# A change to a kernel

A Trainium2 kernel in Tile. Each change is traced through the code before it is run; then its result is given, and at the end why.

## The inputs

From the reference program:

~~~python
kernel_name = 'mk_recurrent_d2_jaxref_r4_5bc175'
~~~

The reference program's inputs, by name, type and shape:

~~~text
L0_attn_x: float32 [4, 1024, 256]
L0_attn_Wz: float32 [256, 256]
L0_attn_bz: float32 [256]
L0_attn_Wh: float32 [256, 256]
L0_attn_bh: float32 [256]
L0_ffn_gate_weight: float32 [16, 256]
L0_ffn_e_bias: float32 [16]
L0_ffn_gate_proj: float32 [16, 128, 256]
L0_ffn_up_proj: float32 [16, 128, 256]
L0_ffn_down_proj: float32 [16, 256, 128]
L1_attn_theta: float32 [16, 16]
L1_attn_W_c: float32 [256, 256]
L1_attn_b_c: float32 [256]
L1_ffn_router_w: float32 [16, 256]
L1_ffn_correction_bias: float32 [16]
L1_ffn_gate_w: float32 [16, 256, 64]
L1_ffn_up_w: float32 [16, 256, 64]
L1_ffn_down_w: float32 [16, 64, 256]
L1_ffn_shared_gate_w: float32 [512, 256]
L1_ffn_shared_up_w: float32 [512, 256]
L1_ffn_shared_down_w: float32 [256, 512]
~~~

## The kernel

This version passes the check below.

~~~python
from contextlib import ExitStack
import concourse.bass as bass
from concourse.bass_types import dram_disjoint_views
import concourse.tile as tile
from concourse import mybir
from concourse.masks import make_identity
from concourse._compat import with_exitstack
F32 = mybir.dt.float32
F16 = mybir.dt.float16
I32 = mybir.dt.int32
AF = mybir.ActivationFunctionType
ALU = mybir.AluOpType
AX = mybir.AxisListType
P = 128
B, S, D = 4, 1024, 256
NT = S // P
KC = D // P
TB = 512
NQ = S // TB
NS = TB // P
XB, GB, RB, QB, OB = 5, 3, 3, 3, 3
E, G = 16, 4
TOPK = 4
GROUPS0 = ((0, 1), (2, 3))
QUAD = 4
UNIT1 = 2 * P
I1 = 64
WE = 3 * D
def slot_tiles(n, unit):
    most = (n * TOPK // unit + E - 1) * unit // P
    return -(-most // QUAD) * QUAD
EPS = 1e-5
BIG = 1e30
TWO_PI_NORMED = (6.28125, 0.0019353071795864769)
TWO_PI_ANY = (6.28125, 0.00193500518798828125, 3.0199159819567e-07)
INV_2PI = 0.15915494309189535
MARK = P / 2 + 0.5
MAGIC = 12582912.0
HALF_PI = 1.5707963267948966
@with_exitstack
def two_layer_kernel(
    ctx: ExitStack,
    tc: tile.TileContext,
    x: bass.AP,
    wzh: bass.AP,
    b_zh: bass.AP,
    r0w: bass.AP,
    r0b: bass.AP,
    w0: bass.AP,
    theta: bass.AP,
    wc: bass.AP,
    bc: bass.AP,
    r1w: bass.AP,
    r1b: bass.AP,
    w1: bass.AP,
    gus1w: bass.AP,
    ds1w: bass.AP,
    out: bass.AP,
):
    nc = tc.nc
    const = ctx.enter_context(tc.tile_pool(name="const", bufs=1))
    wpool = ctx.enter_context(tc.tile_pool(name="wpool", bufs=1))
    xpool = ctx.enter_context(tc.tile_pool(name="xpool", bufs=1))
    work = ctx.enter_context(tc.tile_pool(name="work", bufs=2))
    small = ctx.enter_context(tc.tile_pool(name="small", bufs=2))
    psum = ctx.enter_context(tc.tile_pool(name="psum", bufs=2, space=bass.MemoryType.PSUM))
    def bank(tag, bufs):
        return psum.tile([P, 512], F32, tag=tag, name=tag, bufs=bufs)
    def halves(dram, b):
        return dram[b].rearrange("(c p) d -> p c d", p=P)
    def load_half(dram, b, q, tag="x", bufs=XB):
        t = xpool.tile([P, NS, D], F32, tag=tag, name=f"{tag}_half", bufs=bufs)
        nc.sync.dma_start(out=t, in_=halves(dram, b)[:, q * NS : (q + 1) * NS, :])
        return t
    x1 = nc.dram_tensor("x1", (B, S, D), F32).ap()
    r0w_sb = const.tile([P, KC, E], F32, tag="r0w", name="r0w_sb")
    nc.sync.dma_start(out=r0w_sb, in_=r0w)
    r0b_sb = const.tile([P, E], F32, tag="r0b", name="r0b_sb")
    nc.sync.dma_start(out=r0b_sb, in_=r0b.partition_broadcast(P))
    wzh_sb = const.tile([P, KC, 2 * D], F32, tag="wzh", name="wzh_sb")
    nc.sync.dma_start(out=wzh_sb, in_=wzh)
    bzh_sb = const.tile([P, 2 * KC], F32, tag="bzh", name="bzh_sb")
    nc.sync.dma_start(out=bzh_sb, in_=b_zh)
    th_sb = const.tile([P, KC], F32, tag="theta", name="th_sb")
    nc.sync.dma_start(out=th_sb, in_=theta)
    wc_sb = const.tile([P, KC, D], F32, tag="wc", name="wc_sb")
    nc.sync.dma_start(out=wc_sb, in_=wc)
    bc_sb = const.tile([P, D], F32, tag="bc", name="bc_sb")
    nc.sync.dma_start(out=bc_sb, in_=bc.partition_broadcast(P))
    r1w_sb = const.tile([P, KC, E], F32, tag="r1w", name="r1w_sb")
    nc.sync.dma_start(out=r1w_sb, in_=r1w)
    r1b_sb = const.tile([P, E], F32, tag="r1b", name="r1b_sb")
    nc.sync.dma_start(out=r1b_sb, in_=r1b.partition_broadcast(P))
    ident = const.tile([P, P], F32, tag="ident", name="ident")
    make_identity(nc, ident)
    runs = {}
    for n in (G, E):
        m = const.tile([P, 2 * NT, n], F32, tag=f"run{n}", name=f"run{n}")
        nc.gpsimd.memset(m, 1.0)
        nc.gpsimd.memset(m[:, :, 0:1], 0.0)
        runs[n] = m
    ones = const.tile([P, P], F32, tag="ones", name="ones")
    nc.gpsimd.memset(ones, 1.0)
    before_ = const.tile([P, P], F32, tag="before", name="before_")
    nc.gpsimd.memset(before_, 1.0)
    nc.gpsimd.affine_select(
        out=before_, in_=before_, compare_op=ALU.is_gt, fill=0.0, base=0, pattern=[[1, P]], channel_multiplier=-1
    )
    NU = max(slot_tiles(B * S, UNIT1) * P // UNIT1, *(slot_tiles(len(g) * S, P) for g in GROUPS0))
    count0 = const.tile([P, NU], F32, tag="count0", name="count0")
    nc.gpsimd.iota(count0, [[1, NU]], base=0, channel_multiplier=0, allow_small_or_imprecise_dtypes=True)
    half_pi = const.tile([P, 1], F32, tag="half_pi", name="half_pi")
    nc.gpsimd.memset(half_pi, HALF_PI)
    hb_sb = const.tile([P, 2 * KC], F32, tag="hb", name="hb_sb")
    nc.vector.tensor_scalar(hb_sb, bzh_sb, 0.5, None, ALU.mult)
    b21_sb = const.tile([P, 2 * KC], F32, tag="b21", name="b21_sb")
    nc.vector.tensor_scalar(b21_sb, bzh_sb, 2.0, 1.0, ALU.mult, ALU.add)
    half = const.tile([P, 1], F32, tag="half", name="half")
    nc.gpsimd.memset(half, 0.5)
    def cos_reduced(dst, src, tmp, parts):
        nc.vector.tensor_scalar(tmp, src, INV_2PI, MAGIC, ALU.mult, ALU.add)
        nc.vector.tensor_scalar(tmp, tmp, MAGIC, None, ALU.subtract)
        at = src
        for part in parts:
            nc.vector.scalar_tensor_tensor(dst, tmp, -part, at, ALU.mult, ALU.add)
            at = dst
        nc.vector.scalar_tensor_tensor(dst, dst, -1.0, dst, ALU.mult, ALU.max)
    cth_tmp = const.tile([P, KC], F32, tag="cth_tmp", name="cth_tmp")
    cth = const.tile([P, KC], F32, tag="cth", name="cth")
    cos_reduced(cth, th_sb, cth_tmp, TWO_PI_ANY)
    nc.scalar.activation(cth, cth, AF.Sin, bias=half_pi, scale=-1.0)
    def norms(halves_):
        n = len(halves_) * NS
        mv = small.tile([P, n, 2], F32, tag="mv", name="mv", bufs=1)
        for i, t in enumerate(halves_):
            stats = small.tile([P, NS, 6], F32, tag="stats", name="stats")
            for c in range(NS):
                nc.vector.bn_stats(stats[:, c, :], t[:, c, :])
                nc.vector.bn_aggr(mv[:, i * NS + c, :], stats[:, c, :])
        va = small.tile([P, n], F32, tag="va", name="va", bufs=1)
        nc.vector.tensor_scalar(va, mv[:, :, 1], EPS, None, ALU.add)
        y = small.tile([P, n], F32, tag="rstd", name="rstd")
        nc.scalar.activation(y, va, AF.Sqrt)
        nc.vector.reciprocal(y, y)
        t = small.tile([P, n], F32, tag="newton", name="newton", bufs=1)
        nc.vector.tensor_tensor(t, y, y, ALU.mult)
        nc.vector.tensor_tensor(t, t, va, ALU.mult)
        nc.vector.tensor_scalar(t, t, -0.5, 1.5, ALU.mult, ALU.add)
        nc.vector.tensor_tensor(y, y, t, ALU.mult)
        shift = small.tile([P, n], F32, tag="shift", name="shift")
        nc.vector.scalar_tensor_tensor(shift, mv[:, :, 0], -1.0, y, ALU.mult, ALU.mult)
        return [(shift[:, i * NS : (i + 1) * NS], y[:, i * NS : (i + 1) * NS]) for i in range(len(halves_))]
    def norm_transposed(halves_, stat, tag):
        xnT = work.tile([P, KC, S], F32, tag="xnT", name="xnT", bufs=2)
        for q in range(NQ):
            xn = halves_[q]
            shift, rstd = stat[q]
            for s in range(NS):
                nc.scalar.activation(
                    xn[:, s, :], xn[:, s, :], AF.Identity, bias=shift[:, s : s + 1], scale=rstd[:, s : s + 1]
                )
            for kc in range(KC):
                tp = bank(tag, 2)
                for s in range(NS):
                    nc.tensor.transpose(tp[:, s * P : (s + 1) * P], xn[:, s, kc * P : (kc + 1) * P], ident)
                if kc == 0:
                    nc.vector.tensor_copy(xnT[:, kc, q * TB : (q + 1) * TB], tp)
                else:
                    nc.scalar.copy(xnT[:, kc, q * TB : (q + 1) * TB], tp)
        return xnT
    def chosen(v, least, quota, n):
        nt = v.shape[1]
        shape = [P, nt, n]
        flat = "p t n -> p (t n)"
        gt = small.tile(shape, F32, tag=f"gt{n}", name=f"gt{n}", bufs=1)
        nc.vector.tensor_tensor(gt, v, least.to_broadcast(shape), ALU.is_gt)
        eq = small.tile(shape, F32, tag=f"eq{n}", name=f"eq{n}", bufs=1)
        nc.vector.tensor_tensor(eq, v, least.to_broadcast(shape), ALU.is_equal)
        above = small.tile([P, nt, 1], F32, tag="above", name="above", bufs=1)
        nc.vector.tensor_reduce(above, gt, AX.X, ALU.add)
        place = small.tile(shape, F32, tag=f"place{n}", name=f"place{n}", bufs=1)
        nc.vector.tensor_tensor_scan(
            place.rearrange(flat), runs[n][:, 0:nt, :].rearrange(flat), eq.rearrange(flat), 0.0, ALU.mult, ALU.add
        )
        nc.vector.tensor_tensor(place, place, above.to_broadcast(shape), ALU.add)
        nc.vector.scalar_tensor_tensor(
            eq.rearrange(flat), place.rearrange(flat), float(quota), eq.rearrange(flat), ALU.is_le, ALU.mult
        )
        nc.vector.tensor_tensor(gt, gt, eq, ALU.add)
        return gt
    def two_of_four(v, tag):
        m = v.shape[1] // 4
        tt = nc.vector.tensor_tensor
        pair = v.rearrange("p (n two) -> p n two", two=2)
        hi = small.tile([P, 2 * m], F32, tag=f"hi{tag}", name=f"hi{tag}", bufs=1)
        lo = small.tile([P, 2 * m], F32, tag=f"lo{tag}", name=f"lo{tag}", bufs=1)
        tt(hi, pair[:, :, 0], pair[:, :, 1], ALU.max)
        tt(lo, pair[:, :, 0], pair[:, :, 1], ALU.min)
        hi2 = hi.rearrange("p (n two) -> p n two", two=2)
        lo2 = lo.rearrange("p (n two) -> p n two", two=2)
        first = small.tile([P, m], F32, tag=f"first{tag}", name=f"first{tag}", bufs=1)
        second = small.tile([P, m], F32, tag=f"second{tag}", name=f"second{tag}", bufs=1)
        rest = small.tile([P, m], F32, tag=f"rest{tag}", name=f"rest{tag}", bufs=1)
        tt(first, hi2[:, :, 0], hi2[:, :, 1], ALU.max)
        tt(second, hi2[:, :, 0], hi2[:, :, 1], ALU.min)
        tt(rest, lo2[:, :, 0], lo2[:, :, 1], ALU.max)
        tt(second, second, rest, ALU.max)
        return first, second
    def route(xnTs, rw, rb, masked_low, tag):
        nt = len(xnTs) * NT
        shape = [P, nt, E]
        flat = "p t e -> p (t e)"
        lg = bank(tag, 2)
        for i, xnT in enumerate(xnTs):
            for c in range(NT):
                at = (i * NT + c) * E
                for kc in range(KC):
                    nc.tensor.matmul(
                        lg[:, at : at + E],
                        lhsT=xnT[:, kc, c * P : (c + 1) * P],
                        rhs=rw[:, kc, :],
                        start=(kc == 0),
                        stop=(kc == KC - 1),
                    )
        sc = small.tile(shape, F32, tag="sc", name="sc", bufs=1)
        nc.scalar.activation(sc.rearrange(flat), lg[:, 0 : nt * E], AF.Tanh, scale=0.5)
        nc.vector.tensor_scalar(sc, sc, 0.5, 0.5, ALU.mult, ALU.add)
        sb = small.tile(shape, F32, tag="sb", name="sb", bufs=1)
        nc.vector.tensor_tensor(sb, sc, rb.unsqueeze(1).to_broadcast(shape), ALU.add)
        first, second = two_of_four(sb.rearrange(flat), "e")
        gs = small.tile([P, nt, G], F32, tag="gs", name="gs", bufs=1)
        gflat = "p t g -> p (t g)"
        nc.vector.tensor_tensor(gs.rearrange(gflat), first, second, ALU.add)
        _, least = two_of_four(gs.rearrange(gflat), "g")
        gm = chosen(gs, least.unsqueeze(2), 2, G)
        four = [P, nt, G, E // G]
        grouped = "p t (g k) -> p t g k"
        nc.vector.tensor_tensor(
            sb.rearrange(grouped, g=G), sb.rearrange(grouped, g=G), gm.unsqueeze(3).to_broadcast(four), ALU.mult
        )
        if masked_low:
            pen = small.tile([P, nt, G], F32, tag="pen", name="pen", bufs=1)
            nc.vector.tensor_scalar(pen, gm, BIG, -BIG, ALU.mult, ALU.add)
            nc.vector.tensor_tensor(
                sb.rearrange(grouped, g=G), sb.rearrange(grouped, g=G), pen.unsqueeze(3).to_broadcast(four), ALU.add
            )
        top = small.tile([P, nt, 8], F32, tag="top", name="top", bufs=1)
        for c in range(nt):
            nc.vector.max(top[:, c, :], sb[:, c, :])
        em = chosen(sb, top[:, :, 3:4], 4, E)
        nc.vector.tensor_tensor(sc, sc, em, ALU.mult)
        return em, sc
    def normalized(comb):
        nt = comb.shape[1]
        den = small.tile([P, nt, 1], F32, tag="cden", name="cden", bufs=1)
        nc.vector.tensor_reduce(den, comb, AX.X, ALU.add)
        nc.vector.tensor_scalar(den, den, 2.0, 2e-20, ALU.mult, ALU.add)
        nc.vector.reciprocal(den, den)
        nc.vector.tensor_tensor(comb, comb, den.to_broadcast([P, nt, E]), ALU.mult)
        return comb
    def places(em, g, unit, step):
        nt = em.shape[1]
        nu = slot_tiles(nt * P, unit) * P // unit
        shape = [P, nt, E]
        flat = "p t e -> p (t e)"
        inside = bank("tp", 2)
        nc.tensor.matmul(inside[:, 0 : nt * E], lhsT=before_, rhs=em.rearrange(flat), start=True, stop=True)
        total = bank("tp", 2)
        nc.tensor.matmul(total[:, 0 : nt * E], lhsT=ones, rhs=em.rearrange(flat), start=True, stop=True)
        in_tile = total[:, 0 : nt * E].rearrange("p (t e) -> p t e", e=E)
        tot = small.tile([P, E, nt], F32, tag=f"eq{E}", name="tot", bufs=1)
        nc.vector.tensor_copy(tot.rearrange("p e t -> p t e"), in_tile)
        upto = small.tile([P, E, nt], F32, tag=f"place{E}", name="upto", bufs=1)
        nc.vector.tensor_tensor_scan(
            upto.rearrange("p e t -> p (e t)"),
            ones[:, 0:1].to_broadcast([P, E * nt]),
            tot.rearrange("p e t -> p (e t)"),
            0.0,
            ALU.mult,
            ALU.add,
        )
        ends = small.tile([P, E + 1], F32, tag="ends", name="ends", bufs=1)
        nc.vector.memset(ends[:, 0:1], 0.0)
        nc.vector.tensor_copy(ends[:, 1 : E + 1], upto[:, :, nt - 1])
        tiles = small.tile([P, E], F32, tag="tiles", name="tiles", bufs=1)
        nc.vector.tensor_tensor(tiles, ends[:, 1 : E + 1], ends[:, 0:E], ALU.subtract)
        nc.vector.tensor_scalar(tiles, tiles, 1.0 / unit, 0.5 - 0.5 / unit, ALU.mult, ALU.add)
        nc.vector.tensor_scalar(tiles, tiles, MAGIC, None, ALU.add)
        nc.vector.tensor_scalar(tiles, tiles, MAGIC, None, ALU.subtract)
        last = small.tile([P, E], F32, tag="last", name="last", bufs=1)
        nc.vector.tensor_tensor_scan(last, ones[:, 0:E], tiles, 0.0, ALU.mult, ALU.add)
        base = small.tile([P, E, 1], F32, tag="base", name="base", bufs=1)
        nc.vector.tensor_tensor(base[:, :, 0], last, tiles, ALU.subtract)
        nc.vector.tensor_scalar(base, base, float(unit), MARK, ALU.mult, ALU.add)
        nc.vector.tensor_tensor(base[:, :, 0], base[:, :, 0], ends[:, 0:E], ALU.subtract)
        nc.vector.tensor_tensor(upto, upto, tot, ALU.subtract)
        nc.vector.tensor_tensor(upto, upto, base.to_broadcast([P, E, nt]), ALU.add)
        pos = small.tile(shape, F32, tag=f"eq{E}", name="pos", bufs=1)
        nc.vector.tensor_tensor(
            pos, inside[:, 0 : nt * E].rearrange("p (t e) -> p t e", e=E), upto.rearrange("p e t -> p t e"), ALU.add
        )
        nc.vector.tensor_tensor(em, pos, em, ALU.mult)
        pos = em
        top = small.tile([P, nt, 8], F32, tag="slot", name="slot", bufs=1)
        for c in range(nt):
            nc.vector.max(top[:, c, :], pos[:, c, :])
        mark = top[:, :, 0:TOPK]
        rest = small.tile([P, nt, TOPK], F32, tag="ptile", name="ptile", bufs=1)
        nc.vector.tensor_scalar(rest, mark, 1.0 / P, MAGIC, ALU.mult, ALU.add)
        nc.vector.tensor_scalar(rest, rest, MAGIC, 1.0 - QUAD * P, ALU.subtract, ALU.mult)
        nc.vector.scalar_tensor_tensor(rest, mark, float(QUAD), rest, ALU.mult, ALU.add)
        quad = small.tile([P, nt, TOPK], F32, tag="pin", name="pin", bufs=1)
        nc.vector.tensor_scalar(quad, mark, 1.0 / (QUAD * P), 0.5 / QUAD - 0.75, ALU.mult, ALU.add)
        nc.vector.tensor_scalar(quad, quad, MAGIC, None, ALU.add)
        nc.vector.tensor_scalar(quad, quad, MAGIC, float(QUAD * P - QUAD), ALU.subtract, ALU.mult)
        row = small.tile([P, nt, TOPK], I32, tag=f"row{g}", name="row", bufs=1)
        nc.vector.scalar_tensor_tensor(row, quad, QUAD * P - 1.0 - QUAD * MARK, rest, ALU.add, ALU.add)
        expert = small.tile([1, nu, 1], F32, tag="expert", name="expert", bufs=1)
        for t in range(0, nu, 16):
            n = min(16, nu - t)
            done = small.tile([1, n, E], F32, tag="wide", name="done")
            nc.vector.tensor_tensor(
                done,
                last[0:1, :].unsqueeze(1).to_broadcast([1, n, E]),
                count0[0:1, t : t + n].unsqueeze(2).to_broadcast([1, n, E]),
                ALU.is_le,
            )
            nc.vector.tensor_reduce(expert[:, t : t + n, :], done, AX.X, ALU.add)
        of_unit = small.tile([1, nu], I32, tag=f"of_unit{g}", name="of_unit", bufs=1)
        nc.vector.tensor_scalar(of_unit, expert[:, :, 0], float(E - 1), float(step), ALU.min, ALU.mult)
        return row, top, of_unit
    def weights_by_slot(comb, top, pos, g):
        nt = comb.shape[1]
        w = small.tile([P, nt, TOPK], F32, tag=f"wk{g}", name="wk", bufs=1)
        for i in range(0, nt, NS):
            ts = slice(i, i + NS)
            shape = [P, NS, TOPK, E]
            hit = small.tile(shape, F32, tag="wide", name="hit")
            nc.vector.tensor_tensor(
                hit,
                pos[:, ts, :].unsqueeze(2).to_broadcast(shape),
                top[:, ts, 0:TOPK].unsqueeze(3).to_broadcast(shape),
                ALU.is_equal,
            )
            nc.vector.tensor_tensor(hit, hit, comb[:, ts, :].unsqueeze(2).to_broadcast(shape), ALU.mult)
            nc.vector.tensor_reduce(w[:, ts, :].unsqueeze(3), hit, AX.X, ALU.add)
        return w
    def twice_silu(dst, t, v):
        nc.scalar.activation(t, v, AF.Tanh, scale=0.5)
        nc.vector.scalar_tensor_tensor(dst, t, 1.0, v, ALU.add, ALU.mult)
    def offset(table, engine, u, cache, most):
        if u not in cache:
            n = min(8, table.shape[1] - u)
            _, values = nc.values_load_multi_w_load_instructions(
                table[0:1, u : u + n],
                engines=[engine],
                min_val=0,
                max_val=most,
                skip_runtime_bounds_check_because="the kernel holds it to the last expert's",
            )
            for i, v in enumerate(values):
                cache[u + i] = v
        return cache[u]
    G1 = len(GROUPS0)
    NSLOT = [slot_tiles(len(s) * S, P) for s in GROUPS0] + [slot_tiles(B * S, UNIT1)]
    rows_in = [nc.dram_tensor(f"rows_in{g}", (n * P, D), F32).ap() for g, n in enumerate(NSLOT)]
    rows_out = [nc.dram_tensor(f"rows_out{g}", (n * P, D), F32).ap() for g, n in enumerate(NSLOT)]
    hidden_rows = nc.dram_tensor("hidden_rows", (B, S, D), F32).ap()
    def by_quads(rows):
        return rows.rearrange("(n p i) d -> n p i d", p=P, i=QUAD)
    def gru(xnT, b):
        hT = work.tile([P, KC, S], F32, tag="big_a", name="hT", bufs=2)
        for q in range(NQ):
            cols = slice(q * TB, (q + 1) * TB)
            for c in range(KC):
                pk, pp = bank("mm", 2), bank("mm", 2)
                for ps, c0 in ((pk, c * P), (pp, D + c * P)):
                    for kc in range(KC):
                        nc.tensor.matmul(
                            ps,
                            lhsT=wzh_sb[:, kc, c0 : c0 + P],
                            rhs=xnT[:, kc, cols],
                            start=(kc == 0),
                            stop=(kc == KC - 1),
                        )
                co = work.tile([P, TB], F32, tag="sg", name="co", bufs=4)
                tg = work.tile([P, TB], F32, tag="act", name="tg", bufs=4)
                v1 = work.tile([P, TB], F32, tag="sg", name="v1", bufs=4)
                nc.scalar.activation(co, pk, AF.Tanh, bias=hb_sb[:, c : c + 1], scale=0.5)
                nc.scalar.activation(tg, pp, AF.Tanh, bias=hb_sb[:, KC + c : KC + c + 1], scale=0.5)
                nc.scalar.activation(v1, pp, AF.Identity, bias=b21_sb[:, KC + c : KC + c + 1], scale=2.0)
                nc.scalar.activation(co, co, AF.Identity, bias=half, scale=-0.5)
                nc.vector.scalar_tensor_tensor(tg, tg, 1.0, v1, ALU.add, ALU.max)
                nc.vector.scalar_tensor_tensor(tg, co, 1.0, tg, ALU.subtract, ALU.mult)
                before = -1.0 if q == 0 else hT[:, c, q * TB - 1 : q * TB]
                nc.vector.tensor_tensor_scan(hT[:, c, cols], co, tg, before, ALU.mult, ALU.add)
            hr = work.tile([P, NS, D], F32, tag="o", name="hr", bufs=OB)
            for s0 in range(0, NS, 2):
                tp = bank("tp", 2)
                for s in (s0, s0 + 1):
                    t = q * NS + s
                    for kc in range(KC):
                        at = (s - s0) * D + kc * P
                        nc.tensor.transpose(tp[:, at : at + P], hT[:, kc, t * P : (t + 1) * P], ident)
                nc.scalar.copy(hr[:, s0 : s0 + 2, :].rearrange("p s d -> p (s d)"), tp)
            nc.scalar.dma_start(out=halves(hidden_rows, b)[:, q * NS : (q + 1) * NS, :], in_=hr)
    def dispatch(g, tokens, row):
        n = len(tokens) * NS * TOPK
        views = dram_disjoint_views(rows_in[g], n)
        for i in range(n):
            c, k = divmod(i, TOPK)
            nc.gpsimd.indirect_dma_start(
                out=views[i],
                out_offset=bass.IndirectOffsetOnAxis(ap=row[:, c, k : k + 1], axis=0),
                in_=tokens[c // NS][:, c % NS, :],
                in_offset=None,
            )
    def experts0(g, of_tile):
        ns = of_tile.shape[1]
        per = QUAD // 2
        offsets, loaded, made = {}, {}, {}
        expert = lambda t: offset(of_tile, mybir.EngineType.PE, t, offsets, (E - 1) * WE)
        def turn(j):
            if j % per == 0:
                xs = work.tile([P, QUAD, D], F32, tag="q", name="xs", bufs=QB)
                nc.scalar.dma_start(out=xs, in_=by_quads(rows_in[g])[j // per])
                loaded[j // per] = xs
            xs = loaded[j // per]
            tp = bank("tp", 2)
            for i in range(2):
                for kc in range(KC):
                    at = (i * KC + kc) * P
                    nc.tensor.transpose(
                        tp[:, at : at + P], xs[:, j % per * 2 + i, kc * P : (kc + 1) * P], ident
                    )
            xT = work.tile([P, 2, KC, P], F32, tag="act", name="xT", bufs=4)
            nc.scalar.copy(xT.rearrange("p i k t -> p (i k t)"), tp)
            return xT
        def hidden(j, xT):
            ps = bank("gu", 2)
            for i in range(2):
                off = expert(2 * j + i)
                for kc in range(KC):
                    nc.tensor.matmul(
                        ps[:, i * D : (i + 1) * D],
                        lhsT=xT[:, i, kc, :],
                        rhs=w0_sb[:, bass.ds(off + kc * D, D)],
                        start=(kc == 0),
                        stop=(kc == KC - 1),
                    )
            gu = ps.rearrange("p (i w h) -> p i w h", i=2, w=2)
            sg = work.tile([P, 2, P], F32, tag="sg", name="sg0", bufs=4)
            h = work.tile([P, 2, P], F32, tag="act", name="h0", bufs=4)
            twice_silu(h, sg, gu[:, :, 0, :])
            nc.vector.tensor_tensor(h, h, gu[:, :, 1, :], ALU.mult)
            return h
        def turn_hidden(h):
            tp = bank("tp", 2)
            for i in range(2):
                nc.tensor.transpose(tp[:, i * P : (i + 1) * P], h[:, i, :], ident)
            hT = work.tile([P, 2, P], F32, tag="sg", name="hT0", bufs=4)
            nc.vector.tensor_copy(hT.rearrange("p i t -> p (i t)"), tp[:, 0 : 2 * P])
            return hT
        def down(j, hT):
            ps = bank("acc", 2)
            for i in range(2):
                nc.tensor.matmul(
                    ps[:, i * D : (i + 1) * D],
                    lhsT=hT[:, i, :],
                    rhs=w0_sb[:, bass.ds(expert(2 * j + i) + 2 * D, D)],
                    start=True,
                    stop=True,
                )
            if j % per == 0:
                made[j // per] = work.tile([P, QUAD, D], F32, tag="o", name="o", bufs=OB)
            o = made[j // per]
            to = o[:, j % per * 2 : j % per * 2 + 2, :].rearrange("p i d -> p (i d)")
            if j % per == per - 1:
                nc.scalar.copy(to, ps)
                nc.scalar.dma_start(out=by_quads(rows_out[g])[j // per], in_=o)
            else:
                nc.vector.tensor_copy(to, ps)
        n = ns // 2
        xT, h, hT = {}, {}, {}
        for j in range(-2, n + 1):
            if j + 2 < n:
                xT[j + 2] = turn(j + 2)
            if 0 <= j + 1 < n:
                h[j + 1] = hidden(j + 1, xT.pop(j + 1))
            if 0 <= j < n:
                hT[j] = turn_hidden(h.pop(j))
            if 0 <= j - 1:
                down(j - 1, hT.pop(j - 1))
            yield
    def gathered(r, g, row, c):
        for k in range(TOPK):
            nc.gpsimd.indirect_dma_start(
                out=r[:, k, :],
                out_offset=None,
                in_=rows_out[g],
                in_offset=bass.IndirectOffsetOnAxis(ap=row[:, c, k : k + 1], axis=0),
            )
    def silu_twice_rows(y):
        for s in range(0, NS, 2):
            t = work.tile([P, 2, D], F32, tag="t", name="t", bufs=1)
            twice_silu(y[:, s : s + 2, :], t, y[:, s : s + 2, :])
    def gated0(g, i, b, row, w):
        for q in range(NQ):
            xs = load_half(x, b, q, "g", GB)
            hr = load_half(hidden_rows, b, q, "g", GB)
            y = work.tile([P, NS, D], F32, tag="y", name="y", bufs=2)
            for s in range(NS):
                c = i * NT + q * NS + s
                r = work.tile([P, TOPK, D], F32, tag="r", name="r", bufs=RB)
                gathered(r, g, row, c)
                nc.scalar.activation(y[:, s, :], r[:, 0, :], AF.Identity, scale=w[:, c, 0:1])
                for k in range(1, TOPK):
                    nc.vector.scalar_tensor_tensor(
                        y[:, s, :], r[:, k, :], w[:, c, k : k + 1], y[:, s, :], ALU.mult, ALU.add
                    )
            silu_twice_rows(y)
            nc.vector.scalar_tensor_tensor(y, y, -0.25, hr, ALU.mult, ALU.mult)
            nc.vector.tensor_tensor(xs, xs, y, ALU.add)
            nc.sync.dma_start(out=halves(x1, b)[:, q * NS : (q + 1) * NS, :], in_=xs)
    def prep0(g):
        hs = {b: [load_half(x, b, q) for q in range(NQ)] for b in GROUPS0[g]}
        xnTs = [norm_transposed(hs[b], norms(hs[b]), "tp") for b in GROUPS0[g]]
        em, comb = route(xnTs, r0w_sb, r0b_sb, False, "tp")
        row, top, of_tile = places(em, g, P, WE)
        dispatch(g, [t for b in GROUPS0[g] for t in hs[b]], row)
        return xnTs, row, weights_by_slot(normalized(comb), top, em, g), of_tile
    def cleared(g, part, parts):
        n = NSLOT[g] // QUAD // parts
        a = by_quads(rows_in[g])[part * n : (part + 1) * n].rearrange("n p i d -> p n (i d)")
        nc.sync.dma_start(out=a, in_=zeros.unsqueeze(1).to_broadcast(a.shape))
    def run(steps, extra={}):
        for i, _ in enumerate(steps):
            if i in extra:
                extra[i]()
    normed = nc.dram_tensor("normed", (B, S, D), F32).ap()
    normedT = nc.dram_tensor("normedT", (B, P, KC * S), F32).ap()
    attended = nc.dram_tensor("attended", (B, S, D), F32).ap()
    shared = nc.dram_tensor("shared", (B, S, D), F32).ap()
    em1 = small.tile([P, B * NT, E], F32, tag="em1", name="em1", bufs=1)
    comb1 = small.tile([P, B * NT, E], F32, tag="comb1", name="comb1", bufs=1)
    def route1(b, tag):
        hs = [load_half(x1, b, q) for q in range(NQ)]
        xnT = norm_transposed(hs, norms(hs), tag)
        for q in range(NQ):
            nc.sync.dma_start(out=halves(normed, b)[:, q * NS : (q + 1) * NS, :], in_=hs[q])
        nc.sync.dma_start(out=normedT[b], in_=xnT.rearrange("p k s -> p (k s)"))
        em, comb = route([xnT], r1w_sb, r1b_sb, True, tag)
        ts = slice(b * NT, (b + 1) * NT)
        nc.vector.tensor_copy(em1[:, ts, :], em)
        nc.vector.tensor_copy(comb1[:, ts, :], normalized(comb))
    def dispatch1():
        row, top, of_unit = places(em1, G1, UNIT1, 1)
        halves1 = []
        for b in range(B):
            for q in range(NQ):
                halves1.append(load_half(normed, b, q))
        dispatch(G1, halves1, row)
        return row, weights_by_slot(comb1, top, em1, G1), of_unit
    def prep1(b):
        xnT = work.tile([P, KC, S], F32, tag="xnT", name="xnT", bufs=2)
        nc.sync.dma_start(out=xnT.rearrange("p k s -> p (k s)"), in_=normedT[b])
        projT = work.tile([P, KC, S], F32, tag="big_a", name="projT", bufs=2)
        for q in range(NQ):
            cols = slice(q * TB, (q + 1) * TB)
            k = work.tile([P, KC, TB], F32, tag="o", name="k", bufs=OB)
            pq = projT[:, :, cols]
            cos_reduced(pq, xnT[:, :, cols], k, TWO_PI_NORMED)
            nc.scalar.activation(pq, pq, AF.Sin, bias=half_pi, scale=-1.0)
            for kc in range(KC):
                nc.vector.tensor_scalar(projT[:, kc, cols], projT[:, kc, cols], cth[:, kc : kc + 1], None, ALU.mult)
        val = w1_sb[:, 4:6, :].rearrange("p w (c d) -> p (w c) d", d=D)
        for c in range(0, NT, 2):
            ps = bank("tp", 2)
            for i in range(2):
                for kc in range(KC):
                    nc.tensor.matmul(
                        ps[:, i * D : (i + 1) * D],
                        lhsT=projT[:, kc, (c + i) * P : (c + i + 1) * P],
                        rhs=wc_sb[:, kc, :],
                        start=(kc == 0),
                        stop=(kc == KC - 1),
                    )
            nc.scalar.copy(val[:, c : c + 2, :].rearrange("p c d -> p (c d)"), ps)
        return xnT, projT, val
    def attend(b, projT, val):
        den = small.tile([P, NT, NQ], F32, tag="den", name="den")
        blocks = []
        for q in range(NQ):
            cols = slice(q * TB, (q + 1) * TB)
            av = [bank("acc", 2) for _ in range(NS // 2)]
            def score(t):
                ps = bank("mm", 2)
                for kc in range(KC):
                    nc.tensor.matmul(
                        ps,
                        lhsT=projT[:, kc, t * P : (t + 1) * P],
                        rhs=projT[:, kc, cols],
                        start=(kc == 0),
                        stop=(kc == KC - 1),
                    )
                es = work.tile([P, TB], F32, tag="act", name="es", bufs=4)
                nc.scalar.activation(es, ps, AF.Exp, scale=0.25, accum_out=den[:, t, q : q + 1])
                return es
            def gather(t, es):
                for s in range(NS):
                    nc.tensor.matmul(
                        av[s // 2][:, (s % 2) * D : (s % 2 + 1) * D],
                        lhsT=es[:, s * P : (s + 1) * P],
                        rhs=val[:, t, :],
                        start=(t == 0 and s % 2 == 0),
                        stop=(t == NT - 1),
                        skip_group_check=True,
                    )
            last = None
            for t in range(NT):
                es = score(t)
                if last is not None:
                    gather(*last)
                last = (t, es)
                yield
            gather(*last)
            sv = work.tile([P, NS, D], F32, tag="o", name="sv", bufs=OB)
            for s in range(0, NS, 2):
                to = sv[:, s : s + 2, :].rearrange("p s d -> p (s d)")
                if s == 0:
                    nc.vector.tensor_copy(to, av[s // 2])
                else:
                    nc.scalar.copy(to, av[s // 2])
            blocks.append(sv)
        rden = small.tile([P, NT], F32, tag="rden", name="rden")
        nc.vector.tensor_tensor(rden, den[:, :, 0], den[:, :, 1], ALU.add)
        nc.vector.reciprocal(rden, rden)
        for q in range(NQ):
            for s in range(NS):
                sv = blocks[q][:, s, :]
                c = q * NS + s
                nc.vector.scalar_tensor_tensor(sv, sv, rden[:, c : c + 1], bc_sb, ALU.mult, ALU.add)
            nc.sync.dma_start(out=halves(attended, b)[:, q * NS : (q + 1) * NS, :], in_=blocks[q])
    NSH = 512 // P
    def share(b, xnT):
        for q in range(NQ):
            xr = xnT[:, :, q * TB : (q + 1) * TB]
            ys = [bank("acc", 2) for _ in range(NS // 2)]
            def hidden(j):
                g, u = bank("mm", 2), bank("gu", 2)
                for ps, w in ((g, s1_sb[:, 0]), (u, s1_sb[:, 1])):
                    for kc in range(KC):
                        nc.tensor.matmul(
                            ps,
                            lhsT=w[:, kc, j * P : (j + 1) * P],
                            rhs=xr[:, kc, :],
                            start=(kc == 0),
                            stop=(kc == KC - 1),
                        )
                sg = work.tile([P, TB], F32, tag="sg", name="sg", bufs=4)
                h = work.tile([P, TB], F32, tag="act", name="act", bufs=4)
                twice_silu(h, sg, g)
                nc.vector.tensor_tensor(h, h, u, ALU.mult)
                return h
            def down(j, h):
                for s in range(NS):
                    nc.tensor.matmul(
                        ys[s // 2][:, (s % 2) * D : (s % 2 + 1) * D],
                        lhsT=h[:, s * P : (s + 1) * P],
                        rhs=ds1_sb[:, j, :],
                        start=(j == 0 and s % 2 == 0),
                        stop=(j == NSH - 1),
                        skip_group_check=True,
                    )
            last = None
            for j in range(NSH):
                h = hidden(j)
                if last is not None:
                    down(*last)
                last = (j, h)
                yield
            down(*last)
            o = work.tile([P, NS, D], F32, tag="o", name="ysh", bufs=OB)
            for s in range(0, NS, 2):
                nc.scalar.mul(o[:, s : s + 2, :].rearrange("p s d -> p (s d)"), ys[s // 2], 0.5)
            nc.scalar.dma_start(out=halves(shared, b)[:, q * NS : (q + 1) * NS, :], in_=o)
    def experts1(of_unit):
        nq = NSLOT[G1] // QUAD
        offsets, made = {}, {}
        def fetch(j):
            xs = w1_sb[:, 9 + j % 3, :].rearrange("p (i d) -> p i d", d=D)
            nc.scalar.dma_start(out=xs, in_=by_quads(rows_in[G1])[j])
            we = w1_sb[:, 6 + j % 3, :].rearrange("p (u n) -> p u n", u=2)
            for u in range(2):
                e = offset(of_unit, mybir.EngineType.SP, 2 * j + u, offsets, E - 1)
                nc.sync.dma_start(out=we[:, u, :], in_=w1[bass.ds(e, 1)].rearrange("a p n -> p (a n)"))
            xT = work.tile([P, KC, QUAD * P], F32, tag="q", name="xT1", bufs=QB)
            for u in range(2):
                tp = bank("tp", 2)
                for kc in range(KC):
                    for i in range(2):
                        at = (kc * 2 + i) * P
                        nc.tensor.transpose(tp[:, at : at + P], xs[:, 2 * u + i, kc * P : (kc + 1) * P], ident)
                to = xT[:, :, u * 2 * P : (u + 1) * 2 * P]
                of = tp.rearrange("p (k t) -> p k t", k=KC)
                if u:
                    nc.scalar.copy(to, of)
                else:
                    nc.vector.tensor_copy(to, of)
            return xT, we
        def hidden(xT, we):
            ps = bank("gu", 2)
            for u in range(2):
                cols = slice(u * 2 * P, (u + 1) * 2 * P)
                for kc in range(KC):
                    nc.tensor.matmul(
                        ps[:, cols],
                        lhsT=we[:, u, kc * P : (kc + 1) * P],
                        rhs=xT[:, kc, cols],
                        start=(kc == 0),
                        stop=(kc == KC - 1),
                    )
            t = work.tile([P, QUAD * P], F32, tag="sg", name="t1", bufs=4)
            h = work.tile([P, QUAD * P], F32, tag="act", name="h1", bufs=4)
            twice_silu(h[I1:P, :], t[0:I1, :], ps[0:I1, :])
            nc.vector.tensor_tensor(h[I1:P, :], h[I1:P, :], ps[I1:P, :], ALU.mult)
            return h, we
        def down(j, h, we):
            o = work.tile([P, QUAD, D], F32, tag="o", name="o1", bufs=OB)
            for u in range(2):
                ps = bank("acc", 2)
                for i in range(2):
                    at = (2 * u + i) * P
                    nc.tensor.matmul(
                        ps[:, i * D : (i + 1) * D],
                        lhsT=h[I1:P, at : at + P],
                        rhs=we[I1:P, u, KC * P :],
                        start=True,
                        stop=True,
                    )
                to = o[:, 2 * u : 2 * u + 2, :].rearrange("p i d -> p (i d)")
                if u:
                    nc.scalar.copy(to, ps)
                else:
                    nc.vector.tensor_copy(to, ps)
            nc.scalar.dma_start(out=by_quads(rows_out[G1])[j], in_=o)
        xT, h = {}, {}
        for j in range(-1, nq + 1):
            if j + 1 < nq:
                xT[j + 1] = fetch(j + 1)
            if 0 <= j < nq:
                h[j] = hidden(*xT.pop(j))
            if 0 <= j - 1:
                down(j - 1, *h.pop(j - 1))
            yield
    def gated1(b, row, w):
        for q in range(NQ):
            at = load_half(attended, b, q, "g", GB)
            y = load_half(shared, b, q, "g", GB)
            for s in range(NS):
                c = b * NT + q * NS + s
                r = work.tile([P, TOPK, D], F32, tag="r", name="r", bufs=RB)
                gathered(r, G1, row, c)
                for k in range(TOPK):
                    nc.vector.scalar_tensor_tensor(
                        y[:, s, :], r[:, k, :], w[:, c, k : k + 1], y[:, s, :], ALU.mult, ALU.add
                    )
            silu_twice_rows(y)
            nc.vector.scalar_tensor_tensor(y, y, 0.5, at, ALU.mult, ALU.mult)
            xs = load_half(x1, b, q, "g", GB)
            nc.vector.tensor_tensor(xs, xs, y, ALU.add)
            nc.sync.dma_start(out=halves(out, b)[:, q * NS : (q + 1) * NS, :], in_=xs)
    zeros = work.tile([P, QUAD * D], F32, tag="y", name="zeros", bufs=2)
    nc.gpsimd.memset(zeros, 0.0)
    w0_sb = wpool.tile([P, E * WE], F32, tag="w", name="w0_sb")
    routed = []
    for g in range(G1):
        cleared(g, 0, 1)
        routed.append(prep0(g))
        if g == 0:
            for i in range(4):
                cols = slice(i * 4 * WE, (i + 1) * 4 * WE)
                nc.sync.dma_start(out=w0_sb[:, cols], in_=w0[:, cols])
        for b, xnT in zip(GROUPS0[g], routed[g][0]):
            gru(xnT, b)
    def combine0(b):
        g = next(g for g, bs in enumerate(GROUPS0) if b in bs)
        gated0(g, GROUPS0[g].index(b), b, routed[g][1], routed[g][2])
    run(experts0(0, routed[0][3]), {4 * i: lambda i=i: cleared(G1, i, 10) for i in range(10)})
    combine0(0)
    combine0(1)
    run(experts0(1, routed[1][3]), {16: lambda: route1(0, "mm"), 29: lambda: route1(1, "mm")})
    combine0(2)
    combine0(3)
    w1_sb = wpool.tile([P, 12, KC * 512], F32, tag="w", name="w1_sb")
    s1_sb = w1_sb[:, 0:3, :].rearrange("p w (k n) -> p w k n", k=KC)
    nc.sync.dma_start(out=s1_sb[:, 0:2], in_=gus1w)
    ds1_sb = s1_sb[:, 2].rearrange("p k (a d) -> p (k a) d", d=D)
    nc.sync.dma_start(out=ds1_sb, in_=ds1w)
    xnT, projT, val = prep1(0)
    run(attend(0, projT, val), {12: lambda: route1(2, "tp")})
    run(share(0, xnT))
    route1(3, "tp")
    row, w, of_unit = dispatch1()
    xnT, projT, val = prep1(1)
    run(attend(1, projT, val))
    run(share(1, xnT))
    xnT, projT, val = prep1(2)
    run(attend(2, projT, val))
    run(experts1(of_unit))
    gated1(0, row, w)
    run(share(2, xnT))
    gated1(1, row, w)
    xnT, projT, val = prep1(3)
    run(attend(3, projT, val))
    gated1(2, row, w)
    run(share(3, xnT))
    gated1(3, row, w)
def _rows(a):
    return a.reshape(-1, P, *a.shape[1:]).swapaxes(0, 1)
def _laid_out(i, np):
    L0, L1 = "L0_ffn_", "L1_ffn_"
    gate0, up0, down0 = (i[L0 + n] for n in ("gate_proj", "up_proj", "down_proj"))
    g1, u1, d1 = (i[L1 + n] for n in ("gate_w", "up_w", "down_w"))
    return {
        "x": i["L0_attn_x"],
        "wzh": _rows(np.concatenate([i["L0_attn_Wz"].T, i["L0_attn_Wh"].T], axis=1)),
        "b_zh": np.concatenate([i["L0_attn_bz"].reshape(KC, P), i["L0_attn_bh"].reshape(KC, P)]).T,
        "r0w": _rows(i[L0 + "gate_weight"].T),
        "r0b": i[L0 + "e_bias"],
        "w0": np.concatenate(
            [
                w
                for e in range(E)
                for w in (
                    *(np.concatenate([gate0[e].T[k], up0[e].T[k]], axis=1) for k in (slice(0, P), slice(P, D))),
                    down0[e].T,
                )
            ],
            axis=1,
        ),
        "theta": i["L1_attn_theta"].reshape(KC, P).T,
        "wc": _rows(i["L1_attn_W_c"].T),
        "bc": i["L1_attn_b_c"],
        "r1w": _rows(i[L1 + "router_w"].T),
        "r1b": i[L1 + "correction_bias"],
        "w1": np.stack(
            [
                np.concatenate([g1[e][0:P], u1[e][0:P], g1[e][P:D], u1[e][P:D], np.concatenate([d1[e], d1[e]])], axis=1)
                for e in range(E)
            ]
        ),
        "gus1w": np.stack([_rows(i[L1 + n].T) for n in ("shared_gate_w", "shared_up_w")], axis=1),
        "ds1w": _rows(i[L1 + "shared_down_w"].T),
    }
def kernel(**inputs):
    import numpy as np
    import concourse.bacc as bacc
    from concourse.bass_utils import run_bass_kernel_spmd
    nc = bacc.Bacc("TRN2", target_bir_lowering=False, num_devices=1)
    arrays, args = {}, []
    for name, a in _laid_out({k: np.asarray(v) for k, v in inputs.items()}, np).items():
        a = np.ascontiguousarray(a)
        arrays[f"in_{name}_dram"] = a
        args.append(
            nc.dram_tensor(f"in_{name}_dram", a.shape, mybir.dt.from_np(a.dtype), kind="ExternalInput").ap()
        )
    args.append(nc.dram_tensor("out_dram", (B, S, D), F32, kind="ExternalOutput").ap())
    with tile.TileContext(nc) as tc:
        two_layer_kernel(tc, *args)
    r = run_bass_kernel_spmd(nc, [arrays], core_ids=[0])
    return r.results[0]["out_dram"]
~~~

## The check

Each version is built for the chip and then run in the instruction-level simulator with its race detector on. The run must end, and the outputs must be finite and agree with the reference within bounds. A version can fail by a data race, a semaphore race, a deadlock, NaN or inf, wrong values, a read of memory that it has not written, or a refusal by the build. The simulator fills memory that was never written with NaN and refuses most reads of bytes that still belong to an earlier tile. Tile gives a tile its slot at its first write; tiles of one tag take their slots in the order in which the code first writes them, while other ready work may be reordered; a deadlock over slots is found when the kernel is built. The race detector takes semaphore waits and drains, with what follows from them, as order. Queue order serves between TensorE's matmuls and transposes, except in the row-tile case below; on another engine it does not order a compute instruction's write after an earlier compute instruction's read, whatever the distance. It also counts as data races, when nothing orders them, two engines on one PSUM bank and 32-partition quadrant, reads included; two matmuls from different row tiles of one tiling mode into one bank and quadrant; and two Pool instructions in which different Q7 cores both read or both write the same 16 partitions, the cores being counted from each operand's start partition. A wait on an engine's compute instruction covers its earlier compute instructions. Most reads of SBUF or PSUM bytes last written under another tensor's name are refused, padding included.

## Change 1, to the kernel above

~~~diff
--- before.py
+++ after.py
@@ -69,7 +69,8 @@
     def halves(dram, b):
         return dram[b].rearrange("(c p) d -> p c d", p=P)
     def load_half(dram, b, q, tag="x", bufs=XB):
-        t = xpool.tile([P, NS, D], F32, tag=tag, name=f"{tag}_half", bufs=bufs)
+        pool = work if tag == "r" else xpool
+        t = pool.tile([P, NS, D], F32, tag=tag, name=f"{tag}_half", bufs=bufs)
         nc.sync.dma_start(out=t, in_=halves(dram, b)[:, q * NS : (q + 1) * NS, :])
         return t
     x1 = nc.dram_tensor("x1", (B, S, D), F32).ap()
@@ -258,14 +259,14 @@
         nc.vector.reciprocal(den, den)
         nc.vector.tensor_tensor(comb, comb, den.to_broadcast([P, nt, E]), ALU.mult)
         return comb
-    def places(em, g, unit, step):
+    def places(em, g, unit, step, tag):
         nt = em.shape[1]
         nu = slot_tiles(nt * P, unit) * P // unit
         shape = [P, nt, E]
         flat = "p t e -> p (t e)"
-        inside = bank("tp", 2)
+        inside = bank(tag, 2)
         nc.tensor.matmul(inside[:, 0 : nt * E], lhsT=before_, rhs=em.rearrange(flat), start=True, stop=True)
-        total = bank("tp", 2)
+        total = bank(tag, 2)
         nc.tensor.matmul(total[:, 0 : nt * E], lhsT=ones, rhs=em.rearrange(flat), start=True, stop=True)
         in_tile = total[:, 0 : nt * E].rearrange("p (t e) -> p t e", e=E)
         tot = small.tile([P, E, nt], F32, tag=f"eq{E}", name="tot", bufs=1)
@@ -396,7 +397,7 @@
                 nc.vector.tensor_tensor_scan(hT[:, c, cols], co, tg, before, ALU.mult, ALU.add)
             hr = work.tile([P, NS, D], F32, tag="o", name="hr", bufs=OB)
             for s0 in range(0, NS, 2):
-                tp = bank("tp", 2)
+                tp = bank("mm", 2)
                 for s in (s0, s0 + 1):
                     t = q * NS + s
                     for kc in range(KC):
@@ -522,21 +523,22 @@
             nc.vector.scalar_tensor_tensor(y, y, -0.25, hr, ALU.mult, ALU.mult)
             nc.vector.tensor_tensor(xs, xs, y, ALU.add)
             nc.sync.dma_start(out=halves(x1, b)[:, q * NS : (q + 1) * NS, :], in_=xs)
-    def prep0(g):
-        hs = {b: [load_half(x, b, q) for q in range(NQ)] for b in GROUPS0[g]}
-        xnTs = [norm_transposed(hs[b], norms(hs[b]), "tp") for b in GROUPS0[g]]
-        em, comb = route(xnTs, r0w_sb, r0b_sb, False, "tp")
-        row, top, of_tile = places(em, g, P, WE)
+    def prep0(g, hs):
+        xnTs = [norm_transposed(hs[b], norms(hs[b]), "mm") for b in GROUPS0[g]]
+        em, comb = route(xnTs, r0w_sb, r0b_sb, False, "mm")
+        row, top, of_tile = places(em, g, P, WE, "mm")
         dispatch(g, [t for b in GROUPS0[g] for t in hs[b]], row)
         return xnTs, row, weights_by_slot(normalized(comb), top, em, g), of_tile
     def cleared(g, part, parts):
         n = NSLOT[g] // QUAD // parts
         a = by_quads(rows_in[g])[part * n : (part + 1) * n].rearrange("n p i d -> p n (i d)")
         nc.sync.dma_start(out=a, in_=zeros.unsqueeze(1).to_broadcast(a.shape))
-    def run(steps, extra={}):
-        for i, _ in enumerate(steps):
+    def run(steps, extra={}, until=None):
+        for i, _ in enumerate(steps, 1):
             if i in extra:
                 extra[i]()
+            if i == until:
+                break
     normed = nc.dram_tensor("normed", (B, S, D), F32).ap()
     normedT = nc.dram_tensor("normedT", (B, P, KC * S), F32).ap()
     attended = nc.dram_tensor("attended", (B, S, D), F32).ap()
@@ -554,7 +556,7 @@
         nc.vector.tensor_copy(em1[:, ts, :], em)
         nc.vector.tensor_copy(comb1[:, ts, :], normalized(comb))
     def dispatch1():
-        row, top, of_unit = places(em1, G1, UNIT1, 1)
+        row, top, of_unit = places(em1, G1, UNIT1, 1, "tp")
         halves1 = []
         for b in range(B):
             for q in range(NQ):
@@ -632,6 +634,7 @@
                 else:
                     nc.scalar.copy(to, av[s // 2])
             blocks.append(sv)
+            yield
         rden = small.tile([P, NT], F32, tag="rden", name="rden")
         nc.vector.tensor_tensor(rden, den[:, :, 0], den[:, :, 1], ALU.add)
         nc.vector.reciprocal(rden, rden)
@@ -689,7 +692,7 @@
         offsets, made = {}, {}
         def fetch(j):
             xs = w1_sb[:, 9 + j % 3, :].rearrange("p (i d) -> p i d", d=D)
-            nc.scalar.dma_start(out=xs, in_=by_quads(rows_in[G1])[j])
+            nc.sync.dma_start(out=xs, in_=by_quads(rows_in[G1])[j])
             we = w1_sb[:, 6 + j % 3, :].rearrange("p (u n) -> p u n", u=2)
             for u in range(2):
                 e = offset(of_unit, mybir.EngineType.SP, 2 * j + u, offsets, E - 1)
@@ -743,7 +746,7 @@
                     nc.scalar.copy(to, ps)
                 else:
                     nc.vector.tensor_copy(to, ps)
-            nc.scalar.dma_start(out=by_quads(rows_out[G1])[j], in_=o)
+            nc.sync.dma_start(out=by_quads(rows_out[G1])[j], in_=o)
         xT, h = {}, {}
         for j in range(-1, nq + 1):
             if j + 1 < nq:
@@ -773,23 +776,29 @@
     zeros = work.tile([P, QUAD * D], F32, tag="y", name="zeros", bufs=2)
     nc.gpsimd.memset(zeros, 0.0)
     w0_sb = wpool.tile([P, E * WE], F32, tag="w", name="w0_sb")
-    routed = []
-    for g in range(G1):
-        cleared(g, 0, 1)
-        routed.append(prep0(g))
-        if g == 0:
-            for i in range(4):
-                cols = slice(i * 4 * WE, (i + 1) * 4 * WE)
-                nc.sync.dma_start(out=w0_sb[:, cols], in_=w0[:, cols])
-        for b, xnT in zip(GROUPS0[g], routed[g][0]):
-            gru(xnT, b)
+    hs = {b: [load_half(x, b, q) for q in range(NQ)] for b in GROUPS0[0]}
+    cleared(0, 0, 1)
+    routed = [prep0(0, hs)]
+    for b, xnT in zip(GROUPS0[0], routed[0][0]):
+        gru(xnT, b)
+    for b in GROUPS0[1]:
+        hs[b] = [load_half(x, b, q, *(("r", RB) if b == GROUPS0[1][-1] else ())) for q in range(NQ)]
+    for i in range(4):
+        cols = slice(i * 4 * WE, (i + 1) * 4 * WE)
+        nc.sync.dma_start(out=w0_sb[:, cols], in_=w0[:, cols])
+    cleared(1, 0, 1)
+    routed.append(prep0(1, hs))
+    for b, xnT in zip(GROUPS0[1], routed[1][0]):
+        gru(xnT, b)
     def combine0(b):
         g = next(g for g, bs in enumerate(GROUPS0) if b in bs)
         gated0(g, GROUPS0[g].index(b), b, routed[g][1], routed[g][2])
-    run(experts0(0, routed[0][3]), {4 * i: lambda i=i: cleared(G1, i, 10) for i in range(10)})
+    run(experts0(0, routed[0][3]), {4 * i + 1: lambda i=i: cleared(G1, i, 10) for i in range(10)})
     combine0(0)
     combine0(1)
-    run(experts0(1, routed[1][3]), {16: lambda: route1(0, "mm"), 29: lambda: route1(1, "mm")})
+    route1(0, "mm")
+    route1(1, "mm")
+    run(experts0(1, routed[1][3]))
     combine0(2)
     combine0(3)
     w1_sb = wpool.tile([P, 12, KC * 512], F32, tag="w", name="w1_sb")
@@ -798,16 +807,19 @@
     ds1_sb = s1_sb[:, 2].rearrange("p k (a d) -> p (k a) d", d=D)
     nc.sync.dma_start(out=ds1_sb, in_=ds1w)
     xnT, projT, val = prep1(0)
-    run(attend(0, projT, val), {12: lambda: route1(2, "tp")})
-    run(share(0, xnT))
+    route1(2, "tp")
     route1(3, "tp")
     row, w, of_unit = dispatch1()
+    run(attend(0, projT, val))
+    run(share(0, xnT))
     xnT, projT, val = prep1(1)
     run(attend(1, projT, val))
     run(share(1, xnT))
     xnT, projT, val = prep1(2)
-    run(attend(2, projT, val))
+    rest = attend(2, projT, val)
+    run(rest, until=NT + 1)
     run(experts1(of_unit))
+    run(rest)
     gated1(0, row, w)
     run(share(2, xnT))
     gated1(1, row, w)
~~~

### Trace

1. The hunks, in order:
 - `load_half` takes pool `work` when the tag is "r".
 - `places` gains `tag`, which names the two PSUM banks `inside` and `total`.
 - The hidden-row transposes in `gru` move from "tp" to "mm".
 - `prep0` receives `hs` and uses "mm" throughout.
 - `run` counts from 1 and gains `until`.
 - `dispatch1` passes "tp".
 - `attend` yields once more after each block.
 - `experts1` moves its row load and its store to the sync queue.
 - The driver preloads group 1 (two halves under "r"), loads `w0` later, and moves `route1(0..3)` and `dispatch1` earlier.
 - `attend(2)` is split around `experts1`.

2. Shape and space of the "r" loads. The new tile is `[P, NS, D]` = [128, 4, 256] F32, 4096 bytes per partition. The old one is `work.tile([P, TOPK, D] ... tag="r", bufs=RB)`, also [128, 4, 256] with three buffers. Pool, tag and count agree, so no space is added. The starred tuple gives `tag="r", bufs=3` only for b = 3. Those two tiles are written by sync DMA, normalised in place by ScalarE, and last read by `dispatch(1, ...)`. The gathers that next use "r" are in `combine0(0)`, later in code order. The slots are therefore free by then.

3. Can the earlier loads block the sync queue for ever? Tag "x" has five slots. Batches 0 and 1 take four and batch 2, q = 0 takes the fifth. Batch 2, q = 1 waits for a release by the indirect DMAs of `dispatch(0, ...)`. Those need `row`, the normalised tokens and `cleared(0, 0, 1)`, which is on sync and traced before them. They need neither `w0` nor a later load. The wait ends, then the `w0_sb` slices follow, and `experts0` comes later still. `zeros` is set by `nc.gpsimd.memset` before any `cleared`.

4. Does moving work to "mm" exhaust its two banks? In `norm_transposed` each bank is copied out within its trip. `route` holds one, `lg`, until Tanh. `places` then takes `inside` and `total`, which is two; `total` goes after the copy to `tot`, `inside` after the add to `pos`, with no further bank requested between. In `gru`, `pk` and `pp` are consumed by four activations before the transposes ask for a bank. The PSUM total stays at tags tp, mm, gu, acc with two each, eight banks. The width nt * E = 16 * 16 = 256 fits one bank of 512; in `dispatch1` it is 32 * 16 = 512, exactly one bank.

5. Loop counts in `run`. For group 0, `slot_tiles(2048, 128)` is 64 + 15 = 79, rounded to 80. So n = 40 and the range from -2 through 40 gives 43 yields. Keys `4 * i + 1` are 1, 5, ..., 37 with counting from 1, the same points as 0, 4, ..., 36 before. All ten parts run. NSLOT[2] is 160, so each part clears 4 of 40 quads and the whole of `rows_in[2]` is written.

6. Moved `route1(0)` and `route1(1)`: is x1 ready? `combine0(0)` and `combine0(1)` write x1 for batches 0 and 1 just before. Group 1's `row1`, `wk1` and `of_unit1` have their own tags, so the new routing cannot overwrite them. `em` in tag "gt16" and `comb` in "sc" were already consumed by `places` and `weights_by_slot`. For 2 and 3, `combine0(2)` and `combine0(3)` come first.

7. `dispatch1` now precedes `attend(0)`. It reads `em1`, `comb1` and `normed` for all four batches; `route1(0)` to `route1(3)` have all been traced by that line. Its eight halves use five "x" slots, the last three waiting for dispatches of the first tokens, which need the first tokens, `row` and the earlier `cleared` stores. Nothing later is required.

8. Slots of "xnT", two buffers. `prep1(0)` holds one until `share(0)`. `route1(2)` takes the other, stores it to `normedT` and transposes from it no more. `route1(3)` needs a slot while the first is still held. Must it wait for the first? Slots come from the free pool, so the slot released by `route1(2)` serves. Its release needs the router matmuls and one sync store, both earlier. This closes; `prep1(1)` then takes that same slot or the first.

9. The split `attend(2)`. For q = 0 there are eight yields in the t loop, then `gather(*last)`, the copies to `sv`, `blocks.append(sv)` and the ninth yield. `until=NT + 1` is 9, so it stops there. The generator is referenced by `rest`, so `break` does not close it. Held at that point: `sv` (one "o"), `den`, `projT` (one "big_a"), `xnT`, and `val` in `w1_sb[:, 4:6, :]`. Both `av` banks and every `es` are finished.

10. Does `experts1` then starve? It uses tags q, tp, gu, sg, act, acc and o. "o" has three slots with one kept by `sv`. `o1` for j = 0 takes the second, j = 1 the third, j = 2 needs one free: the pool returns j = 0's after its store, which waits only for the copies of `down(0)`. The same holds at j = 20 and j = 39. The kept slot is not needed, so the held `sv` costs overlap only. At resume, the second `sv` needs one slot, freed by the last stores. The weight and row areas are columns 6 to 8 and 9 to 11, disjoint from `val` at 4 to 5 and `s1_sb` at 0 to 2.

11. The sync queue in `experts1`. Trip j traces fetch(j+1), hidden(j), down(j-1). The store of j-1 waits on PE, ScalarE and VectorE work for j-1, whose inputs were fetched earlier on the same queue. The load into area `9 + j % 3` waits for transposes three trips back. No arrow points forward. The Trainium skill's DMA page says DMAs on one queue are not ordered by that queue and need a completion wait; Tile supplies these from tracked accesses, for `rows_in` after dispatch and for `rows_out` before `gathered`. Register offsets stay on SP, the engine of the weight DMA.

12. Resume: `run(rest)` executes q = 1, with `den[:, :, 1]` written by its eight score steps, then `rden`, both blocks and the store to `attended`. `gated1(2)` reads that later. The extra yield in the unsplit calls changes nothing, since `run` drains them.

13. The riskiest access is the `sv` tile kept in tag "o" across all forty `o1` tiles, closed by allocation from free slots with two left. The next is `xnT` of `prep1(0)` across two routes, closed likewise. A strictly rotating allocator would make the first a build deadlock, the remaining doubt. No race, unwritten read or changed value was found. The forecast is a pass.

Verdict before the run: it passes the check (chance of passing: 85 in 100).

### Result

The version passed the check.

## Why change 1 passed

A near version deadlocked:

~~~text
DeadlockException: Deadlock detected!
Tile g_half_8565 (needed by I-8566, InstDMACopy from kernel.py::74) is waiting for a slot of tag 'g' of pool 'xpool' (bufs=3); all of that tag's slots are held by g_half_8482, g_half_8484, g_half_8561.
Tile acc_6861 (needed by I-6862, InstMatmult from kernel.py::736) is waiting for a slot of tag 'acc' (without tag= or offset=, a tile's tag is its name) of pool 'psum' (bufs=2); all of that tag's slots are held by acc_6705, acc_6706.
Tile xT1_6998 (needed by I-7004, InstTensorCopy from kernel.py::711) is waiting for a slot of tag 'q' of pool 'work' (bufs=3); all of that tag's slots are held by xT1_6873, xT1_6926, xT1_6962.
[cut]
~~~

From that version to this one:

~~~diff
--- before.py
+++ after.py
@@ -635,4 +635,5 @@
                     nc.scalar.copy(to, av[s // 2])
             blocks.append(sv)
+            yield
         rden = small.tile([P, NT], F32, tag="rden", name="rden")
         nc.vector.tensor_tensor(rden, den[:, :, 0], den[:, :, 1], ALU.add)
@@ -817,5 +818,5 @@
     xnT, projT, val = prep1(2)
     rest = attend(2, projT, val)
-    run(rest, until=NT)
+    run(rest, until=NT + 1)
     run(experts1(of_unit))
     run(rest)
~~~

The easiest place to break is the pause inside `attend(2, projT, val)` while `experts1` is built. `av = [bank("acc", 2) for _ in range(NS // 2)]` takes both "acc" banks, and `experts1` also asks for `bank("acc", 2)` in `down`.

NT is 8. In the near version `until=NT` stops at the eighth yield of the first block, after `score(7)` and `gather(6)`. The closing `gather(*last)` and the copies to `sv` then come after `experts1` in code order. The message shows this: `acc_6861` waits while `acc_6705` and `acc_6706` hold the tag. Those are likely the two `av` banks. They are freed only by copies into `sv`, a tile of tag "o". Tiles of one tag are first written in code order, so that `sv` stands behind every `o1`, and each `o1` needs an "acc" bank. The circle closes. The `xT1` and `g_half` waits are likely consequences.

In this version the added `yield` follows `blocks.append(sv)`, and `until=NT + 1` stops there. The last gather and both copies precede `experts1`, so both banks come free. One `sv` keeps one of three "o" slots, and two serve the `o1` tiles. The deciding rule is Tile's first-write order within a tag.

On a chip. No chip run of this version is shown, and a pass in the simulator leaves that open.

The trace in hindsight. The forecast was right. Step 9 decided it: it counts eight yields, places the ninth after `blocks.append(sv)` and finds "Both `av` banks and every `es` are finished." Step 10 closes the kept "o" slot.

One statement is false. Step 4 says "`pk` and `pp` are consumed by four activations"; three read those banks (`co` from `pk`, `tg` and `v1` from `pp`), and the fourth activation reads `co`. The conclusion about "mm" stands.

Step 13 left a guess about a strictly rotating allocator and ranked `sv` first; the build succeeded with `sv` held, which settles that doubt. The near failure was instead on "acc", at the boundary step 9 had traced.

To carry over. When a generator is paused so that another stage can be built, list every tile still held at the exact yield. Where the held tiles leave the other stage no slot of their tag, check that their releasing instructions do not need a tag that the other stage first writes earlier in code order.
